# A change to a kernel

A Trainium2 kernel in raw Bass. Each change is traced through the code before it is run; then its result is given, and at the end why.

## The inputs

The reference program's inputs, by name, type and shape:

~~~text
L0_attn_x: float32 [16, 1024, 256]
L0_attn_W_qkv: float32 [256, 768]
L0_attn_b_qkv: float32 [768]
L0_attn_W_proj: float32 [256, 256]
L0_attn_b_proj: float32 [256]
L0_ffn_W_r: float32 [256, 256]
L0_ffn_W_k: float32 [256, 256]
L0_ffn_W_v: float32 [256, 256]
L0_ffn_mu_r: float32 [256]
L0_ffn_mu_k: float32 [256]
~~~

## The kernel

This version passes the check below. Parts that the changes do not touch are left out, as marked.

~~~python
from contextlib import ExitStack
import numpy as np
import concourse.bass as bass
import concourse.mybir as mybir
F32 = mybir.dt.float32
BF16 = mybir.dt.bfloat16
ALU = mybir.AluOpType
ACT = mybir.ActivationFunctionType
P = 128
B, T, C = 16, 1024, 256
H, HS = 16, 16
EPS = 1e-5
CC = C // P
TT = T // P
CH = 256
CT = CH // P
NCH = T // CH
G = 4
NG = H // G
QC = 512
NQC = T // QC
KQ = QC // P
TERMS_Q = (0, 0, 0, 1, 1, 2)
TERMS_K = (0, 1, 2, 0, 1, 0)
NT = len(TERMS_Q)
KR = NT * HS
NP = 3
VW = HS + 1
VPAD = 32 - VW
NEG = -1e30
SCALE = HS ** -0.5
class Event:
    def __init__(self, sem, value):
        self.sem, self.value = sem, value
class Counter:
    def __init__(self, sem):
        self.sem, self.value = sem, 0
    def bump(self, by):
        self.value += by
        return Event(self, self.value)
    def now(self):
        return Event(self, self.value)
class Queue:
    def __init__(self):
        self.ops, self.reached = [], {}
    def wait(self, *events):
        for e in events:
            if e is not None and self.reached.get(e.sem, 0) < e.value:
                self.reached[e.sem] = e.value
                self.ops.append(lambda eng, s=e.sem.sem, v=e.value: eng.wait_ge(s, v))
    def do(self, make, after=(), sig=None, by=1):
        self.wait(*after)
        if sig is None:
            self.ops.append(make)
            return None
        self.ops.append(lambda eng, s=sig.sem: make(eng).then_inc(s, by))
        return sig.bump(by)
    def play(self, eng):
        for op in self.ops:
            op(eng)
def macaron(nc, x, w_r, w_k, w_v, mu_r, mu_k, w_qk, b_qk, w_vv, b_v, w_p, b_p, rope_c, rope_s, out, nb=B):
    ctx = ExitStack()
    with ctx:
        def sb(name, shape, dt=F32):
            return ctx.enter_context(nc.sbuf_tensor(name, shape, dt))
        def counter(name):
            return Counter(ctx.enter_context(nc.semaphore(name)))
        XR = 3
        RS = 3
        x_sb = sb("x_sb", [P, XR, TT, C])
        xt_sb = sb("xt_sb", [P, 2, CT, C])
        xn_sb = sb("xn_sb", [P, 2, CC, CH + 1])
        dif_sb = sb("dif_sb", [P, 2, CC, CH])
        xk_sb = sb("xk_sb", [P, CC, CH])
        ka_sb = sb("ka_sb", [P, 2, CC, CH])
        st_sb = sb("st_sb", [P, 2, CT, 6])
        mv_sb = sb("mv_sb", [P, 2, CT, 2])
        rs_sb = sb("rs_sb", [P, 2, CT])
        mhalf_sb = sb("mhalf_sb", [P, CT])
        qb_sb = sb("qb_sb", [P, 2, 2, CH])
        sw_sb = sb("sw_sb", [P, 2, 2, CH])
        part_sb = sb("part_sb", [P, NP, 4, T], BF16)
        v_sb = sb("v_sb", [P, 2, TT, H * VW + VPAD])
        qr_sb = sb("qr_sb", [P, RS, G, T], BF16)
# ... lines 85 to 93 stand in the diff
        wr_sb = sb("wr_sb", [P, CC, C])
        wk_sb = sb("wk_sb", [P, CC, C])
        wv_sb = sb("wv_sb", [P, CC, C])
        wqk_sb = sb("wqk_sb", [P, CC, 2 * C])
        wvv_sb = sb("wvv_sb", [P, CC, C])
        wp_sb = sb("wp_sb", [P, NG, C])
        mur_sb = sb("mur_sb", [P, CC])
        muk_sb = sb("muk_sb", [P, CC])
        bqk_sb = sb("bqk_sb", [P, 4])
# ... lines 103 to 113 stand in the diff
        x_in = [[counter(f"x_in{r}_{c}") for c in range(NCH)] for r in range(XR)]
        x_out = [[counter(f"x_out{r}_{c}") for c in range(NCH)] for r in range(XR)]
# ... lines 116 to 121 stand in the diff
        pe_dense = counter("pe_dense")
        act_exp = counter("act_exp")
        act_dense = counter("act_dense")
        dve_max = counter("dve_max")
        dve_dense = counter("dve_dense")
        pool_mask = counter("pool_mask")
        pool_dense = counter("pool_dense")
        setup = counter("setup")
        setup_dve = counter("setup_dve")
        pe, act, dve, pool, sp = (Queue() for _ in range(5))
        def chunked(w):
            return w.rearrange("(c p) n -> p c n", p=P)
        ev_zero = pool.do(lambda e: e.memset(wp_sb[:, :, :], 0.0), sig=setup)
        const_loads = [
            (wr_sb[:, :, :], chunked(w_r)), (wk_sb[:, :, :], chunked(w_k)), (wv_sb[:, :, :], chunked(w_v)),
            (wqk_sb[:, :, :], chunked(w_qk)), (wvv_sb[:, :, :], chunked(w_vv)),
            (mur_sb[:, :], mu_r), (muk_sb[:, :], mu_k), (bqk_sb[:, :], b_qk),
            (bv_sb[:, :], b_v.broadcast_to([P, C])), (cos_sb[:, :], rope_c), (sin_sb[:, :], rope_s),
        ]
        def load_x(b, c):
            r = b % XR
            src = x[b].rearrange("(t p) c -> p t c", p=P)[:, c * CT:(c + 1) * CT, :]
            return sp.do(lambda e: e.dma_start(x_sb[:, r, c * CT:(c + 1) * CT, :], src),
                         after=[x_out[r][c].now()], sig=x_in[r][c], by=16)
        x_ready = {}
        for c in range(NCH):
            x_ready[0, c] = load_x(0, c)
        for dst, src in const_loads:
            sp.do(lambda e, d=dst, s=src: e.dma_start(d, s), sig=consts, by=16)
        sp.wait(ev_zero)
        for g in range(NG):
            for j in range(G):
                h = G * g + j
                sp.do(lambda e, g=g, j=j, h=h: e.dma_start(wp_sb[32 * j:32 * j + HS, g, :], w_p[h * HS:(h + 1) * HS, :]),
                      sig=consts, by=16)
        sp.do(lambda e: e.dma_start(wp_sb[HS:HS + 1, 0, :], b_p), sig=consts, by=16)
        ev_const = consts.now()
        for b in range(1, min(nb, XR)):
            for c in range(NCH):
# ... lines 161 to 186 stand in the diff
                ev = dve.do(lambda e, t=t: e.bn_stats(st_sb[:, s, t, :], x_sb[:, r, c * CT + t, :]),
# ... lines 188 to 229 stand in the diff
        def by_half(ap):
            return ap.rearrange("p (t n) -> p t n", t=CT)
        last_xn = {}
        def ffn_chunk(b, c, s, finish=None):
# ... lines 234 to 291 stand in the diff
        FFN_STEPS = 10
        def qkv_chunk(b, c, s):
            ev_xt = yield from layernorm(b, c, s)
            ev_xn = transposed(s, ev_xt)
            yield
            biased, turned = [], []
            for n in range(2):
                ev = product([(halves(m), [(wqk_sb[:, cc, (2 * n + m) * P:(2 * n + m + 1) * P],
                                            xn_sb[:, s, cc, 1:CH + 1]) for cc in range(CC)]) for m in range(2)], [ev_xn])
# ... lines 301 to 309 stand in the diff
                        sig=swapped[n], by=16)
                biased.append(eb)
                turned.append(es)
# ... lines 313 to 326 stand in the diff
            sin = sin_sb[:, cols].rearrange("p (o n) -> p o n", o=1).broadcast_to([P, 2, CH])
            q = [qb_sb[:, n, :, :] for n in range(2)]
            w = [sw_sb[:, n, :, :] for n in range(2)]
            part = [[part_sb[:, i, 2 * n:2 * n + 2, cols] for i in range(NP)] for n in range(2)]
            ev1, ev2, ev3, ev4, ev5, ev6 = [{} for _ in range(6)]
            def turn(n):
                ev1[n] = pool.do(lambda e: e.tensor_tensor(q[n], q[n], cos, ALU.mult), after=[biased[n], turned[n]],
                                 sig=pool_dense)
                ev2[n] = dve.do(lambda e: e.tensor_tensor(w[n], w[n], sin, ALU.mult), after=[turned[n]], sig=dve_dense)
# ... lines 336 to 345 stand in the diff
            def middle(n):
# ... lines 347 to 354 stand in the diff
                if step < len(todo):
                    todo[step](0)
                if step > 0:
                    todo[step - 1](1)
                yield
        QKV_STEPS = 14
        def proj_chunk(b, c):
# ... lines 362 to 374 stand in the diff
                    active.append(chunks[started])
                    started, progress = started + 1, 0
                for g in list(active):
                    if next(g, "end") == "end":
                        active.remove(g)
                    else:
                        yield
                progress += 1
        def store(b, c):
            r = b % XR
            dst = out[b].rearrange("(t p) c -> p t c", p=P)[:, c * CT:(c + 1) * CT, :]
            sp.do(lambda e: e.dma_start(dst, x_sb[:, r, c * CT:(c + 1) * CT, :]), after=[x_ready[b, c]],
                  sig=x_out[r][c], by=16)
            if b + XR < nb:
# ... lines 389 to 402 stand in the diff
        def gather_rows(n):
# ... lines 404 to 410 stand in the diff
                        dst[t * HS:(t + 1) * HS, slot, :, :], part_sb[base:base + 64, part, tile, :]),
# ... lines 412 to 483 stand in the diff
            b, g, qc, kb, width, buf, ready = tick
# ... lines 485 to 499 stand in the diff
        def run(gen, n=None):
            while n is None or n > 0:
                if gen is None or next(gen, "end") == "end":
                    return
                if n is not None:
                    n -= 1
        def attention_tick(n, qc, kb, before, fill):
            b, g = divmod(n, NG)
            slot = n % RS
            buf = count["tick"] % 2
            count["tick"] += 1
            skip = max(0, kb - KQ * qc) * P
            width = QC - skip
            q0 = qc * QC + skip
            later = None
            for j in range(G):
                u = count["score"]
                count["score"] += 1
# ... lines 518 to 532 stand in the diff
                ready = pool.do(lambda e: e.affine_select(out=diag, in_=diag, compare_op=ALU.is_ge, fill=0.0, base=0,
                                                          pattern=[[0, G], [1, P]], channel_multiplier=-1),
                                after=[e2], sig=pool_mask)
            return (b, g, qc, kb, width, buf, ready), later
        def due(now, start, stop, steps):
            return max(0, min(steps, -(-steps * (now + 1 - start) // (stop - start))))
        run(first_ffn(0, alone=True))
        run(qkv(0, alone=True))
        gather_rows(0)
        gather_rows(1)
        run(max_units(0))
        n_groups = nb * NG
        ticks = [(qc, kb) for qc in range(NQC) for kb in range(KQ * (qc + 1))]
        NTK = len(ticks)
        GATHER_AT = 6
        before, later = None, None
        for b in range(nb):
            streams = []
            if b > 0:
                streams.append([projection(b - 1), NCH, 3, 7, 0])
                streams.append([second_ffn(b - 1), NCH * FFN_STEPS, 7, NG * NTK - 1, 0])
            if b + 1 < nb:
                streams.append([first_ffn(b + 1), NCH * FFN_STEPS, 0, NTK + GATHER_AT - 3, 0])
                streams.append([qkv(b + 1), NCH * QKV_STEPS, NTK + GATHER_AT - 2, 2 * NTK + GATHER_AT, 0])
            for g in range(NG):
                n = b * NG + g
                maxima = [max_units(n + 1), MAX_STEPS, 0] if n + 1 < n_groups else None
                for k, (qc, kb) in enumerate(ticks):
                    at = g * NTK + k
                    if k == GATHER_AT and n + 2 < n_groups:
                        gather_rows(n + 2)
                    def fill(p, at=at, k=k):
                        run(later, 1)
                        if maxima is not None:
                            goal = due(k * G + p, 0, (NTK - 1) * G, MAX_STEPS)
                            run(maxima[0], goal - maxima[2])
                            maxima[2] = goal
                        for st in streams:
                            goal = due(at * G + p, st[2] * G, st[3] * G, st[1])
                            run(st[0], goal - st[4])
                            st[4] = goal
                    before, nl = attention_tick(n, qc, kb, before, fill)
                    if nl is not None:
                        run(later)
                        later = nl
                if maxima is not None:
                    run(maxima[0])
            for st in streams:
                run(st[0])
        run(later)
        run(pv(before))
        run(projection(nb - 1))
        run(second_ffn(nb - 1, alone=True))
        for r in range(XR):
            for c in range(NCH):
                sp.wait(x_out[r][c].now())
        block = ctx.enter_context(nc.Block())
        @block.tensor
        def _(eng):
            pe.play(eng)
        @block.scalar
        def _(eng):
            act.play(eng)
        @block.vector
        def _(eng):
            dve.play(eng)
        @block.gpsimd
        def _(eng):
            pool.play(eng)
        @block.sync
        def _(eng):
            sp.play(eng)
def rope_tables():
    pos = np.arange(T, dtype=np.float32)[:, None]
    i = np.arange(1, HS // 2 + 1, dtype=np.float32)[None]
    theta = (np.float32(1.0) / np.float32(10000.0) ** (np.float32(2.0) * (i - np.float32(1.0)) / np.float32(HS))).astype(np.float32)
    ang = (pos * theta).astype(np.float32)
    cos, sin = np.cos(ang).T, np.sin(ang).T
    signed = np.stack([-sin, sin])
    cos = np.broadcast_to(cos[None, None, :, None, :], (2, 2, HS // 2, G, T))
    signed = np.broadcast_to(signed[None, :, :, None, :], (2, 2, HS // 2, G, T))
    return (np.ascontiguousarray(cos.reshape(P, T), dtype=np.float32),
            np.ascontiguousarray(signed.reshape(P, T), dtype=np.float32))
def kernel(L0_attn_x, L0_attn_W_qkv, L0_attn_b_qkv, L0_attn_W_proj, L0_attn_b_proj, L0_ffn_W_r, L0_ffn_W_k,
# ... lines 617 to 620 left out
    w = np.asarray(L0_attn_W_qkv).reshape(C, 2, 2, G, 3, HS // 2, 2)
    bq = np.asarray(L0_attn_b_qkv).reshape(2, 2, G, 3, HS // 2, 2)
    w_qk = w[:, :, :, :, 0:2].transpose(0, 4, 1, 2, 6, 5, 3).reshape(C, 2 * C)
    b_qk = bq[:, :, :, 0:2].transpose(3, 0, 1, 5, 4, 2).reshape(4, P).T
    w_v = np.asarray(L0_attn_W_qkv).reshape(C, H, 3, HS)[:, :, 2].reshape(C, C)
    b_v = np.asarray(L0_attn_b_qkv).reshape(H, 3, HS)[:, 2].reshape(1, C)
    rope_c, rope_s = rope_tables()
    arrays = {
        "x": x,
        "w_r": np.asarray(L0_ffn_W_r).T, "w_k": np.asarray(L0_ffn_W_k).T, "w_v": np.asarray(L0_ffn_W_v).T,
        "mu_r": np.asarray(L0_ffn_mu_r).reshape(CC, P).T, "mu_k": np.asarray(L0_ffn_mu_k).reshape(CC, P).T,
# ... lines 632 to 642 left out
~~~

## The check

Each version is built for the chip and then run in the instruction-level simulator with its race detector on. The run must end, and the outputs must be finite and agree with the reference within bounds. A version can fail by a data race, a semaphore race, a deadlock, NaN or inf, wrong values, a read of memory that it has not written, or a refusal by the build. The simulator fills memory that was never written with NaN and refuses most reads of bytes that still belong to an earlier tile. The race detector takes semaphore waits and drains, with what follows from them, as order. Queue order serves between TensorE's matmuls and transposes, except in the row-tile case below; on another engine it does not order a compute instruction's write after an earlier compute instruction's read, whatever the distance. It also counts as data races, when nothing orders them, two engines on one PSUM bank and 32-partition quadrant, reads included; two matmuls from different row tiles of one tiling mode into one bank and quadrant; and two Pool instructions in which different Q7 cores both read or both write the same 16 partitions, the cores being counted from each operand's start partition. A wait on an engine's compute instruction covers its earlier compute instructions. Most reads of SBUF or PSUM bytes last written under another tensor's name are refused, padding included.

## Change 1, to the kernel above

~~~diff
--- before.py
+++ after.py
@@ -85,9 +85,10 @@
         kr_sb = sb("kr_sb", [P, RS, G, T], BF16)
         pt_sb = sb("pt_sb", [P, 2, G, QC])
         yt_sb = sb("yt_sb", [P, 2, QC])
-        den_sb = sb("den_sb", [P, QC])
+        den_sb = sb("den_sb", [P, 2, G * QC // P])
+        rden_sb = sb("rden_sb", [P, QC])
         yn_sb = sb("yn_sb", [P, NG, T])
-        mx_sb = sb("mx_sb", [P, 2, G * TT])
+        mx_sb = sb("mx_sb", [P, 2, 2, G * TT])
         mres_sb = sb("mres_sb", [P, 2, G * TT])
         mp_sb = sb("mp_sb", [P, 2, NP, G * TT], BF16)
         mt_sb = sb("mt_sb", [P, 2, P], BF16)
@@ -103,11 +104,11 @@
         bv_sb = sb("bv_sb", [P, C])
         cos_sb = sb("cos_sb", [P, T])
         sin_sb = sb("sin_sb", [P, T])
-        mask_sb = sb("mask_sb", [P, T], BF16)
+        mask_sb = sb("mask_sb", [P, 2, QC], BF16)
         id_sb = sb("id_sb", [P, P])
         idb_sb = sb("idb_sb", [P, P], BF16)
         ps_s = ctx.enter_context(nc.psum_tensor("ps_s", [P, 2, QC], F32))
-        ps_m = ctx.enter_context(nc.psum_tensor("ps_m", [P, 2, T], F32))
+        ps_m = ctx.enter_context(nc.psum_tensor("ps_m", [P, 4, QC], F32))
         ps_y = ctx.enter_context(nc.psum_tensor("ps_y", [P, QC], F32))
         ps_d = ctx.enter_context(nc.psum_tensor("ps_d", [P, QC], F32))
         consts = counter("consts")
@@ -116,6 +117,8 @@
         swapped = [counter("swapped_q"), counter("swapped_k")]
         rows_in = [counter(f"rows_in{r}") for r in range(RS)]
         mrows_in = [counter(f"mrows_in{r}") for r in range(RS)]
+        den_out = [counter("den_out0"), counter("den_out1")]
+        den_in = [counter("den_in0"), counter("den_in1")]
         pe_score = counter("pe_score")
         pe_maxs = counter("pe_maxs")
         pe_pv = counter("pe_pv")
@@ -161,26 +164,26 @@
                 x_ready[b, c] = load_x(b, c)
         pool.do(lambda e: e.memset(id_sb[:, :], 0.0), sig=setup)
         pool.do(lambda e: e.memset(idb_sb[:, :], 0.0), sig=setup)
-        ev_mz = pool.do(lambda e: e.memset(mask_sb[:, :], 0.0), sig=setup)
+        ev_mz = pool.do(lambda e: e.memset(mask_sb[:, :, :], 0.0), sig=setup)
         pool.wait(ev_mz)
         for t in (id_sb, idb_sb):
             pool.do(lambda e, t=t: e.affine_select(out=t[:, :], in_=t[:, :], compare_op=ALU.not_equal, fill=1.0,
                                                    base=0, pattern=[[-1, P]], channel_multiplier=1), sig=setup)
-        pool.do(lambda e: e.affine_select(out=mask_sb[:, T - P:T], in_=mask_sb[:, T - P:T], compare_op=ALU.is_ge,
+        pool.do(lambda e: e.affine_select(out=mask_sb[:, 1, QC - P:QC], in_=mask_sb[:, 1, QC - P:QC], compare_op=ALU.is_ge,
                                           fill=NEG, base=0, pattern=[[-1, P]], channel_multiplier=1), sig=setup)
+        dve.do(lambda e: e.memset(rden_sb[:, :], 1.0), sig=setup_dve)
         ev_ones = dve.do(lambda e: e.memset(kr_sb[KR:KR + NP, :, :, :], 1.0), sig=setup_dve)
         pool.do(lambda e: e.memset(mhalf_sb[:, :], -0.5), sig=setup)
         ev_setup = pool.do(lambda e: e.memset(v_sb[:, :, :, :], 1.0), sig=setup)
         ev_wv = dve.do(lambda e: e.tensor_scalar(wv_sb[:, :, :], wv_sb[:, :, :], 0.25, None, ALU.mult),
                        after=[ev_const], sig=setup_dve)
         for q in (pe, act, dve, pool):
-            q.wait(ev_const, ev_setup)
+            q.wait(ev_const, ev_setup, ev_ones)
         pe.wait(ev_wv)
-        readers = {}
-        def used(name, event):
-            readers.setdefault(name, []).append(event)
-        def claim(*names):
-            return [e for n in names for e in readers.pop(n, ())]
+        sp.wait(ev_ones)
+        done = {}
+        def last(*step):
+            return done.get(step)
         def layernorm(b, c, s):
             r = b % XR
             for t in range(CT):
@@ -188,42 +191,43 @@
                             after=[x_ready[b, c]], sig=dve_dense)
             for t in range(CT):
                 ev_mv = dve.do(lambda e, t=t: e.bn_aggr(mv_sb[:, s, t, :], st_sb[:, s, t, :]),
-                               after=[ev] + claim(("mv", s)), sig=dve_dense)
+                               after=[ev, last("rstd", s)], sig=dve_dense)
             yield
             ev = pool.do(lambda e: e.tensor_scalar(rs_sb[:, s, :], mv_sb[:, s, :, 1], EPS, None, ALU.add),
-                         after=[ev_mv] + claim(("rs", s)), sig=pool_dense)
-            used(("mv", s), ev)
+                         after=[ev_mv, last("normed", s)], sig=pool_dense)
+            done["rstd", s] = ev
             ev = pool.do(lambda e: e.tensor_tensor(rs_sb[:, s, :], rs_sb[:, s, :], mhalf_sb[:, :], ALU.pow),
                          after=[ev], sig=pool_dense)
             yield
             for t in range(CT):
                 ev_xt = dve.do(lambda e, t=t: e.tensor_scalar(
                     xt_sb[:, s, t, :], x_sb[:, r, c * CT + t, :], mv_sb[:, s, t, 0:1], rs_sb[:, s, t:t + 1],
-                    ALU.subtract, ALU.mult), after=[ev] + claim(("xt", s)), sig=dve_dense)
-            used(("rs", s), ev_xt)
+                    ALU.subtract, ALU.mult), after=[ev, last("transposed", s), last("x_added", s)], sig=dve_dense)
+            done["normed", s] = ev_xt
             yield
             return ev_xt
         def transposed(s, ev_xt, ev_carry=None):
-            pe.wait(ev_xt, *claim("ps_d"))
+            pe.wait(ev_xt, last("dense_out"))
             for cc in range(CC):
                 for t in range(CT):
-                    last = (cc, t) == (CC - 1, CT - 1)
+                    final = (cc, t) == (CC - 1, CT - 1)
                     ev = pe.do(lambda e, cc=cc, t=t: e.transpose(
                         ps_d[:, cc * CH + t * P:cc * CH + (t + 1) * P], xt_sb[:, s, t, cc * P:(cc + 1) * P],
-                        id_sb[:, :]), sig=pe_dense if last else None)
-            used(("xt", s), ev)
+                        id_sb[:, :]), sig=pe_dense if final else None)
+            done["transposed", s] = ev
             e2 = act.do(lambda e: e.activation(xn_sb[:, s, :, 1:CH + 1],
                                                ps_d[:, :].rearrange("p (c n) -> p c n", c=CC), ACT.Copy),
-                        after=[ev, ev_carry] + claim(("xn", s)), sig=act_dense)
-            used("ps_d", e2)
+                        after=[ev, ev_carry, last("mixed", s), last("carried", s), last("v_made", s)],
+                        sig=act_dense)
+            done["dense_out",] = e2
             return e2
         def product(parts, after):
-            pe.wait(*after, *claim("ps_d"))
+            pe.wait(*after, last("dense_out"))
             for n, (cols, pairs) in enumerate(parts):
                 for k, (l, r) in enumerate(pairs):
-                    last = n == len(parts) - 1 and k == len(pairs) - 1
+                    final = n == len(parts) - 1 and k == len(pairs) - 1
                     ev = pe.do(lambda e, cols=cols, l=l, r=r, k=k, m=len(pairs): e.matmul(
-                        ps_d[:, cols], l, r, start=(k == 0), stop=(k == m - 1)), sig=pe_dense if last else None)
+                        ps_d[:, cols], l, r, start=(k == 0), stop=(k == m - 1)), sig=pe_dense if final else None)
             return ev
         def halves(n):
             return slice(n * CH, (n + 1) * CH)
@@ -234,58 +238,57 @@
             r = b % XR
             ev_xt = yield from layernorm(b, c, s)
             if c == 0:
-                ev_carry = pool.do(lambda e: e.memset(xn_sb[:, s, :, 0:1], 0.0), after=claim(("xn", s)), sig=pool_dense)
+                ev_carry = pool.do(lambda e: e.memset(xn_sb[:, s, :, 0:1], 0.0), after=[last("mixed", s)], sig=pool_dense)
             else:
                 sp_, ev_prev = last_xn[b]
                 ev_carry = pool.do(lambda e: e.tensor_copy(xn_sb[:, s, :, 0:1], xn_sb[:, sp_, :, CH:CH + 1]),
-                                   after=[ev_prev] + claim(("xn", s)), sig=pool_dense)
-                used(("xn", sp_), ev_carry)
+                                   after=[ev_prev, last("mixed", s)], sig=pool_dense)
+                done["carried", sp_] = ev_carry
             ev_xn = transposed(s, ev_xt, ev_carry)
             last_xn[b] = (s, ev_xn)
             yield
             cur, prev = xn_sb[:, s, :, 1:CH + 1], xn_sb[:, s, :, 0:CH]
             ev_d = pool.do(lambda e: e.tensor_tensor(dif_sb[:, s, :, :], cur, prev, ALU.subtract),
-                           after=[ev_xn, ev_carry] + claim(("dif", s)), sig=pool_dense)
+                           after=[ev_xn, ev_carry, last("r_made", s)], sig=pool_dense)
             yield
             for cc in range(CC):
                 ev_xk = dve.do(lambda e, cc=cc: e.scalar_tensor_tensor(
                     out=xk_sb[:, cc, :], in0=dif_sb[:, s, cc, :], scalar=muk_sb[:, cc:cc + 1],
-                    in1=xn_sb[:, s, cc, 0:CH], op0=ALU.mult, op1=ALU.add), after=[ev_d] + claim("xk"), sig=dve_dense)
+                    in1=xn_sb[:, s, cc, 0:CH], op0=ALU.mult, op1=ALU.add), after=[ev_d, last("k_made")], sig=dve_dense)
             for cc in range(CC):
                 ev_xr = dve.do(lambda e, cc=cc: e.scalar_tensor_tensor(
                     out=dif_sb[:, s, cc, :], in0=dif_sb[:, s, cc, :], scalar=mur_sb[:, cc:cc + 1],
                     in1=xn_sb[:, s, cc, 0:CH], op0=ALU.mult, op1=ALU.add), after=[ev_xk], sig=dve_dense)
-            used(("xn", s), ev_xr)
-            used(("xn", s), ev_d)
+            done["mixed", s] = ev_xr
             yield
             ev = product([(halves(m), [(wk_sb[:, cc, m * P:(m + 1) * P], xk_sb[:, cc, :]) for cc in range(CC)])
                           for m in range(CC)], [ev_xk])
-            used("xk", ev)
+            done["k_made",] = ev
             ev_relu = act.do(lambda e: e.activation(ka_sb[:, s, :, :], by_half(ps_d[:, :]), ACT.Relu),
-                             after=[ev] + claim(("ka", s)), sig=act_dense)
-            used("ps_d", ev_relu)
+                             after=[ev, last("kv_made", s)], sig=act_dense)
+            done["dense_out",] = ev_relu
             yield
             ev_ka = act.do(lambda e: e.activation(ka_sb[:, s, :, :], ka_sb[:, s, :, :], ACT.Square),
                            after=[ev_relu], sig=act_dense)
             ev = product([(halves(t), [(dif_sb[:, s, cc, t * P:(t + 1) * P], wr_sb[:, cc, :]) for cc in range(CC)])
                           for t in range(CT)], [ev_xr])
-            used(("dif", s), ev)
+            done["r_made", s] = ev
             ev_th = act.do(lambda e: e.activation(xt_sb[:, s, :, :], by_half(ps_d[:, :]), ACT.Tanh, scale=0.5),
-                           after=[ev] + claim(("xt", s)), sig=act_dense)
-            used("ps_d", ev_th)
+                           after=[ev, last("transposed", s)], sig=act_dense)
+            done["dense_out",] = ev_th
             yield
             ev = product([(halves(t), [(ka_sb[:, s, cc, t * P:(t + 1) * P], wv_sb[:, cc, :]) for cc in range(CC)])
                           for t in range(CT)], [ev_ka])
-            used(("ka", s), ev)
+            done["kv_made", s] = ev
             ev_u = dve.do(lambda e: e.scalar_tensor_tensor(
                 out=xt_sb[:, s, :, :], in0=xt_sb[:, s, :, :], scalar=1.0, in1=by_half(ps_d[:, :]),
                 op0=ALU.add, op1=ALU.mult), after=[ev, ev_th], sig=dve_dense)
-            used("ps_d", ev_u)
+            done["dense_out",] = ev_u
             yield
             xc = x_sb[:, r, c * CT:(c + 1) * CT, :]
             x_ready[b, c] = pool.do(lambda e: e.tensor_tensor(xc, xc, xt_sb[:, s, :, :], ALU.add),
                                     after=[ev_u, x_ready[b, c]], sig=pool_dense)
-            used(("xt", s), x_ready[b, c])
+            done["x_added", s] = x_ready[b, c]
             if finish is not None:
                 finish(b, c)
             yield
@@ -301,9 +304,9 @@
                 for m in range(2):
                     eb = act.do(lambda e, m=m, n=n: e.activation(
                         qb_sb[:, n, m, :], ps_d[:, halves(m)], ACT.Identity, bias=bqk_sb[:, 2 * n + m:2 * n + m + 1]),
-                        after=[ev] + claim(("qb", n)), sig=act_dense)
-                used("ps_d", eb)
-                sp.wait(eb, *claim(("sw", n)))
+                        after=[ev, last("low_made", n)], sig=act_dense)
+                done["dense_out",] = eb
+                sp.wait(eb, last("turned", n))
                 for q in range(4):
                     es = sp.do(lambda e, n=n, q=q: e.dma_start(
                         sw_sb[32 * q:32 * q + 32, n, :, :], qb_sb[32 * (q ^ 1):32 * (q ^ 1) + 32, n, :, :]),
@@ -313,14 +316,14 @@
                 yield
             ev = product([(halves(t), [(xn_sb[:, s, cc, 1 + t * P:1 + (t + 1) * P], wvv_sb[:, cc, :])
                                        for cc in range(CC)]) for t in range(CT)], [ev_xn])
-            used(("xn", s), ev)
+            done["v_made", s] = ev
             for t in range(CT):
                 dst = v_sb[:, b % 2, c * CT + t, 0:H * VW].rearrange("p (h w) -> p h w", w=VW)[:, :, 0:HS]
                 v_ready[b] = dve.do(lambda e, t=t, dst=dst: e.tensor_tensor(
                     dst, ps_d[:, halves(t)].rearrange("p (h d) -> p h d", d=HS),
                     bv_sb[:, :].rearrange("p (h d) -> p h d", d=HS), ALU.add),
-                    after=[ev] + claim(("v", b % 2)), sig=dve_dense)
-            used("ps_d", v_ready[b])
+                    after=[ev, last("pv", b % 2)], sig=dve_dense)
+            done["dense_out",] = v_ready[b]
             yield
             cols = slice(c * CH, (c + 1) * CH)
             cos = cos_sb[:, cols].rearrange("p (o n) -> p o n", o=1).broadcast_to([P, 2, CH])
@@ -336,10 +339,10 @@
             def add(n):
                 ev3[n] = dve.do(lambda e: e.tensor_tensor(q[n], q[n], w[n], ALU.add), after=[ev1[n], ev2[n]],
                                 sig=dve_dense)
-                used(("sw", n), ev3[n])
+                done["turned", n] = ev3[n]
             def high(n):
                 ev4[n] = act.do(lambda e: e.activation(part[n][0], q[n], ACT.Copy),
-                                after=[ev3[n]] + claim("part_act"), sig=act_dense)
+                                after=[ev3[n], last("all_gathered")], sig=act_dense)
             def rest(n):
                 ev5[n] = pool.do(lambda e: e.tensor_tensor(q[n], q[n], part[n][0], ALU.subtract), after=[ev4[n]],
                                  sig=pool_dense)
@@ -347,8 +350,8 @@
                 ev6[n] = act.do(lambda e: e.activation(part[n][1], q[n], ACT.Copy), after=[ev5[n]], sig=act_dense)
             def low(n):
                 ev = pool.do(lambda e: e.tensor_tensor(part[n][2], q[n], part[n][1], ALU.subtract),
-                             after=[ev6[n]] + claim("part_pool"), sig=pool_dense)
-                used(("qb", n), ev)
+                             after=[ev6[n], last("all_gathered")], sig=pool_dense)
+                done["low_made", n] = ev
                 parts_ready[b] = parts_ready.get(b, []) + [ev4[n], ev6[n], ev]
             todo = [turn, add, high, rest, middle, low]
             for step in range(len(todo) + 1):
@@ -362,13 +365,13 @@
             r = b % XR
             ev = product([(halves(t), [(yn_sb[:, g, (c * CT + t) * P:(c * CT + t + 1) * P], wp_sb[:, g, :])
                                        for g in range(NG)]) for t in range(CT)], y_ready[b])
-            used("yn", ev)
+            done["projected",] = ev
             xc = x_sb[:, r, c * CT:(c + 1) * CT, :]
             x_ready[b, c] = dve.do(lambda e: e.tensor_tensor(xc, xc, by_half(ps_d[:, :]), ALU.add),
                                    after=[ev, x_ready[b, c]], sig=dve_dense)
-            used("ps_d", x_ready[b, c])
-            yield
-        def overlap(chunks, lag):
+            done["dense_out",] = x_ready[b, c]
+            yield
+        def staggered(chunks, lag):
             active, started, progress = [], 0, lag
             while active or started < len(chunks):
                 if progress >= lag and started < len(chunks):
@@ -389,14 +392,14 @@
                 x_ready[b + XR, c] = load_x(b + XR, c)
         def first_ffn(b, alone=False):
             chunks = [ffn_chunk(b, c, c % 2 if alone else 0) for c in range(NCH)]
-            return overlap(chunks, 5 if alone else FFN_STEPS)
+            return staggered(chunks, 5 if alone else FFN_STEPS)
         def qkv(b, alone=False):
-            return overlap([qkv_chunk(b, c, c % 2 if alone else 0) for c in range(NCH)], 10)
+            return staggered([qkv_chunk(b, c, c % 2 if alone else 0) for c in range(NCH)], 10)
         def second_ffn(b, alone=False):
             chunks = [ffn_chunk(b, c, c % 2 if alone else 1, store) for c in range(NCH)]
-            return overlap(chunks, 5 if alone else FFN_STEPS)
+            return staggered(chunks, 5 if alone else FFN_STEPS)
         def projection(b):
-            return overlap([proj_chunk(b, c) for c in range(NCH)], 1)
+            return staggered([proj_chunk(b, c) for c in range(NCH)], 1)
         v_ready, parts_ready, y_ready = {}, {}, {}
         rows_ready, mrows_ready = {}, {}
         count = {"score": 0, "maxs": 0, "tick": 0, "y": 0}
@@ -404,7 +407,7 @@
             b, g = divmod(n, NG)
             slot, m, base = n % RS, g // 2, 64 * (g % 2)
             assert len(parts_ready[b]) == 6 * NCH
-            sp.wait(*parts_ready[b], *claim(("rows", slot)))
+            sp.wait(*parts_ready[b], last("scores", slot))
             for dst, tile, terms in ((kr_sb, 2 + m, TERMS_K), (qr_sb, m, TERMS_Q)):
                 for t, part in enumerate(terms):
                     ev = sp.do(lambda e, dst=dst, tile=tile, t=t, part=part: e.dma_start(
@@ -412,72 +415,78 @@
                         sig=rows_in[slot], by=16)
             rows_ready[n] = ev
             if g == NG - 1:
-                used("part_act", ev)
-                used("part_pool", ev)
+                done["all_gathered",] = ev
         MAX_ORDER = [i for k in range(TT // 2) for i in (TT - 1 - k, k)]
         def max_units(n):
             slot, two = n % RS, n % 2
             for i in MAX_ORDER:
                 for j in range(G):
-                    u = count["maxs"]
-                    count["maxs"] += 1
-                    width = (i + 1) * P
-                    pe.wait(rows_ready[n], *claim(("ps_m", u % 2)))
-                    for k0 in range(0, width, QC):
-                        k1 = min(width, k0 + QC)
-                        ev = pe.do(lambda e, u=u, i=i, j=j, k0=k0, k1=k1: e.matmul(
-                            ps_m[:, u % 2, k0:k1], qr_sb[0:KR, slot, j, i * P:(i + 1) * P],
-                            kr_sb[0:KR, slot, j, k0:k1], start=True, stop=True),
-                            sig=pe_maxs if k1 == width else None)
-                    e2 = dve.do(lambda e, u=u, i=i, j=j, width=width: e.tensor_tensor_reduce(
-                        ps_m[:, u % 2, 0:width], ps_m[:, u % 2, 0:width], mask_sb[:, T - width:T], 1.0, -3e38,
-                        ALU.add, ALU.max, mx_sb[:, two, j * TT + i:j * TT + i + 1]),
-                        after=[ev] + claim(("mx", two)), sig=dve_max)
-                    used(("ps_m", u % 2), e2)
-                    yield
+                    for piece in range(i // KQ + 1):
+                        u = count["maxs"] % 4
+                        count["maxs"] += 1
+                        k0 = piece * QC
+                        width = min(QC, (i + 1) * P - k0)
+                        pe.wait(rows_ready[n], last("max_taken", u))
+                        ev = pe.do(lambda e, u=u, i=i, j=j, k0=k0, width=width: e.matmul(
+                            ps_m[:, u, 0:width], qr_sb[0:KR, slot, j, i * P:(i + 1) * P],
+                            kr_sb[0:KR, slot, j, k0:k0 + width], start=True, stop=True), sig=pe_maxs)
+                        m0 = QC - width if k0 + width == (i + 1) * P else 0
+                        done["max_taken", u] = dve.do(lambda e, u=u, i=i, j=j, piece=piece, width=width, m0=m0, diag=(k0 + width == (i + 1) * P): e.tensor_tensor_reduce(
+                            ps_m[:, u, 0:width], ps_m[:, u, 0:width],
+                            mask_sb[:, 1, m0:QC] if diag else mask_sb[:, 0, 0:width], 1.0, -3e38,
+                            ALU.add, ALU.max, mx_sb[:, two, piece, j * TT + i:j * TT + i + 1]),
+                            after=[ev, last("max_parts", two)], sig=dve_max)
+                        yield
+            late = [mx_sb[:, two, piece, :].rearrange("p (j i) -> p j i", i=TT)[:, :, KQ:TT] for piece in range(2)]
+            e1 = dve.do(lambda e: e.tensor_tensor(late[0], late[0], late[1], ALU.max), after=[dve_max.now()], sig=dve_max)
             hi, mid, lo = (mp_sb[:, two, i, :] for i in range(NP))
-            e1 = dve.do(lambda e: e.tensor_scalar(hi, mx_sb[:, two, :], -1.0, None, ALU.mult),
-                        after=[dve_max.now()] + claim(("mp", two)), sig=dve_max)
-            e1 = dve.do(lambda e: e.scalar_tensor_tensor(out=mres_sb[:, two, :], in0=mx_sb[:, two, :], scalar=-1.0,
+            e1 = dve.do(lambda e: e.tensor_scalar(hi, mx_sb[:, two, 0, :], -1.0, None, ALU.mult),
+                        after=[e1, last("max_transposed", two)], sig=dve_max)
+            e1 = dve.do(lambda e: e.scalar_tensor_tensor(out=mres_sb[:, two, :], in0=mx_sb[:, two, 0, :], scalar=-1.0,
                                                          in1=hi, op0=ALU.mult, op1=ALU.subtract), after=[e1], sig=dve_max)
-            used(("mx", two), e1)
+            done["max_parts", two] = e1
             e1 = dve.do(lambda e: e.tensor_copy(mid, mres_sb[:, two, :]), after=[e1], sig=dve_max)
             ev_mp = dve.do(lambda e: e.tensor_tensor(lo, mres_sb[:, two, :], mid, ALU.subtract), after=[e1], sig=dve_max)
             yield
             nrow = NP * G * TT
             mt_ps = ps_d[:, 0:P // 2].bitcast(BF16)
             ev = pe.do(lambda e: e.transpose(mt_ps[0:nrow, :], mp_sb[:, two, :, :].rearrange("p i n -> p (i n)"),
-                                             idb_sb[:, :]), after=[ev_mp] + claim("ps_d"), sig=pe_dense)
-            used(("mp", two), ev)
+                                             idb_sb[:, :]), after=[ev_mp, last("dense_out")], sig=pe_dense)
+            done["max_transposed", two] = ev
             e2 = act.do(lambda e: e.activation(mt_sb[0:nrow, two, :], mt_ps[0:nrow, :], ACT.Copy),
-                        after=[ev] + claim(("mt", two)), sig=act_dense)
-            used("ps_d", e2)
+                        after=[ev, last("max_rows", two)], sig=act_dense)
+            done["dense_out",] = e2
             mrows_ready[n] = sp.do(lambda e: e.dma_start(
                 qr_sb[KR:KR + NP, slot, :, :].rearrange("o j (i q) -> o (j i) q", q=P), mt_sb[0:nrow, two, :]),
                 after=[e2], sig=mrows_in[slot], by=16)
-            used(("mt", two), mrows_ready[n])
-            yield
-        MAX_STEPS = G * TT + 2
+            done["max_rows", two] = mrows_ready[n]
+            yield
+        MAX_STEPS = G * sum(i // KQ + 1 for i in range(TT)) + 2
+        NORM_WAIT = 3
         def normalise(b, g, qc, ev_pv):
             k = count["y"] % 2
             count["y"] += 1
-            e1 = act.do(lambda e: e.activation(yt_sb[:, k, :], ps_y[:, :], ACT.Copy), after=[ev_pv] + claim(("yt", k)),
-                        sig=act_dense)
-            used("ps_y", e1)
+            e1 = act.do(lambda e: e.activation(yt_sb[:, k, :], ps_y[:, :], ACT.Copy),
+                        after=[ev_pv, last("normalised", k)], sig=act_dense)
+            done["y_out",] = e1
+            spread = sp.do(lambda e: e.dma_start(den_sb[:, k, :], yt_sb[HS:HS + 32 * (G - 1) + 1:32, k, :]),
+                           after=[e1, last("gathered_back", k)], sig=den_out[k], by=16)
             def later():
+                for _ in range(NORM_WAIT):
+                    yield
+                e2 = dve.do(lambda e: e.reciprocal(den_sb[:, k, :], den_sb[:, k, :]), after=[spread], sig=dve_dense)
+                back = sp.do(lambda e: e.dma_start(rden_sb[0:32 * (G - 1) + 1:32, :], den_sb[:, k, :]),
+                             after=[e2, last("normalised_any")], sig=den_in[k], by=16)
+                done["gathered_back", k] = back
+                for _ in range(NORM_WAIT):
+                    yield
+                e3 = dve.do(lambda e: e.stream_shuffle(rden_sb[:, :], rden_sb[:, :], [0] * 32), after=[back],
+                            sig=dve_dense)
                 yield
-                e2 = dve.do(lambda e: e.stream_shuffle(den_sb[:, :], yt_sb[:, k, :], [HS] * 32),
-                            after=[e1] + claim("den"), sig=dve_dense)
-                yield
-                for piece in range(KQ):
-                    cols = slice(piece * P, (piece + 1) * P)
-                    e3 = dve.do(lambda e, cols=cols: e.reciprocal(den_sb[:, cols], den_sb[:, cols]), after=[e2],
-                                sig=dve_dense)
-                    yield
                 e4 = pool.do(lambda e: e.tensor_tensor(yn_sb[:, g, qc * QC:(qc + 1) * QC], yt_sb[:, k, :],
-                                                       den_sb[:, :], ALU.mult), after=[e3] + claim("yn"), sig=pool_dense)
-                used(("yt", k), e4)
-                used("den", e4)
+                                                       rden_sb[:, :], ALU.mult), after=[e3, last("projected")],
+                             sig=pool_dense)
+                done["normalised", k] = done["normalised_any",] = e4
                 y_ready[b] = [e4]
             return later()
         def pv(tick):
@@ -485,15 +494,14 @@
             last_kb = KQ * (qc + 1) - 1
             pe.wait(ready, v_ready[b])
             if kb == 0:
-                pe.wait(*claim("ps_y"))
+                pe.wait(last("y_out"))
             for j in range(G):
                 col = (G * g + j) * VW
                 ev = pe.do(lambda e, j=j, col=col: e.matmul(
                     ps_y[32 * j:32 * j + 32, QC - width:QC], v_sb[:, b % 2, kb, col:col + 32],
                     pt_sb[:, buf, j, 0:width], start=(kb == 0), stop=(kb == last_kb)),
                     sig=pe_pv if j == G - 1 else None)
-            used(("pt", buf), ev)
-            readers["v", b % 2] = [ev]
+            done["pt_read", buf] = done["pv", b % 2] = ev
             if kb == last_kb:
                 return normalise(b, g, qc, ev)
             return None
@@ -518,15 +526,15 @@
                 ev = pe.do(lambda e, j=j, u=u: e.matmul(
                     ps_s[:, u % 2, 0:width], kr_sb[0:KR + NP, slot, j, kb * P:(kb + 1) * P],
                     qr_sb[0:KR + NP, slot, j, q0:q0 + width], start=True, stop=True),
-                    after=[rows_ready[n], mrows_ready[n]] + claim(("ps_s", u % 2)), sig=pe_score)
+                    after=[rows_ready[n], mrows_ready[n], last("exp", u % 2)], sig=pe_score)
                 e2 = act.do(lambda e, j=j, u=u: e.activation(pt_sb[:, buf, j, 0:width], ps_s[:, u % 2, 0:width],
                                                              ACT.Exp, scale=SCALE),
-                            after=[ev] + claim(("pt", buf)), sig=act_exp)
-                used(("ps_s", u % 2), e2)
+                            after=[ev, last("pt_read", buf)], sig=act_exp)
+                done["exp", u % 2] = e2
                 if j == 2 and before is not None:
                     later = pv(before)
                 fill(j)
-            readers["rows", slot] = [ev]
+            done["scores", slot] = ev
             ready = e2
             if kb >= KQ * qc:
                 diag = pt_sb[:, buf, :, 0:P]
~~~

### Trace

**Step 1. Hunks in order.**
- Buffers: `den_sb` becomes [128, 2, 16], `rden_sb` [128, 512] is new, `mx_sb` gains a piece axis.
- `mask_sb` becomes [128, 2, 512]; `ps_m` becomes [128, 4, 512].
- Semaphores `den_out` and `den_in`, two each.
- Setup: mask indices, a `rden_sb` memset on VectorE, waits on `ev_ones`.
- `used`/`claim` lists become a `done` dictionary read by `last(...)`, in layernorm, transpose, product, FFN, QKV, projection and gather.
- `overlap` is renamed `staggered`.
- `max_units` works on pieces of at most 512 columns; `MAX_STEPS` changes.
- `normalise` spreads the denominators by DMA, inverts them, returns them, then shuffles.
- `pv` and the scores use `done`.

**Step 2. Space.** The old tensors come to 212,232 bytes per partition: the `x_sb` to `sw_sb` group 51,368, `part_sb` 24,576, `v_sb` 18,368, `qr_sb` and `kr_sb` 49,152, `pt_sb` 16,384, `yt_sb` 4,096, `den_sb` 2,048, `yn_sb` 16,384, the max tensors 1,408, weights and `wp_sb` 16,384, biases and tables 9,248, mask and identities 2,816. `rden_sb` takes the old 2,048; the new `den_sb` adds 128 and `mx_sb` 256, giving 212,616. The Trainium skill on SBUF puts about 208 KiB, 212,992 bytes, as usable. Rounding each tensor to 32 bytes adds about 120; to 64 bytes about 376, about the limit. It fits, narrowly. PSUM remains 2 + 4 + 1 + 1 = 8 banks.

**Step 3. Does one remembered event replace a list of readers safely?**
- `ps_d`: every product, transpose and max transpose waits `last("dense_out")`, and its evacuation is emitted in the same step and overwrites that key. Where two instructions evacuate, the later one is stored and covers the earlier.
- `xn_sb`: the ScalarE write waits `mixed`, `carried` and `v_made`. `ev_d` is no longer listed, but `ev_xk` waits it and `ev_xr` waits `ev_xk`, so `mixed` follows `ev_d`. The Q and K products precede `v_made` on TensorE.
- `mv_sb`: `bn_aggr` waits the Pool reader and its own `bn_stats` event, which is later on VectorE than the previous normalising read.
- `xt_sb`: `ev_xt` waits `transposed` and `x_added`. With lag 5 and ten steps, chunk c+2 (same s) starts only after chunk c's tenth step, so the key already holds c's event.
- `qb_sb`: QKV chunk c+1 starts after ten steps and writes `qb_sb` at its fifth, past chunk c's fourteenth, so `low_made` is set.
- `dif_sb`, `xk_sb`, `ka_sb`, `sw_sb`, `mt_sb`, `mp_sb` each wait their last reader.

No lost reader appears here.

**Step 4. `part_sb`: `done["all_gathered",] = ev` names only the fourth group's DMA.** QKV for b+1 starts at tick 16 with four steps a tick, and `high` is its tenth step, so it is emitted in tick 18. `gather_rows` for g = 3 is emitted at the beginning of tick 18. Do the g = 2 gathers, on another semaphore, get covered? TensorE waits `rows_ready` of that group in the first `max_units` step of tick 12, and ScalarE waits later TensorE events before `high`. Covered.

**Step 5. Max pieces.** For i = 0: one piece, width 128, diagonal, `m0` = 384, the triangular block. For i = 3: one piece, width 512, `m0` = 0. For i = 4: piece 0 has width 512 against zero `mask_sb[:, 0]`; piece 1 has width 128 with `m0` = 384. For i = 7: both pieces are 512, the second masked. Each matmul stays in one bank. `u` cycles 0 to 3, and TensorE waits `last("max_taken", u)`, the VectorE read four pieces earlier.

Is an unwritten `mx_sb` column read? Piece 1 is written only for i of 4 and above, and `late` slices `KQ:TT`, 4 to 7. Piece 0 is written for every i. The merge waits `dve_max.now()`, and `hi` waits the merge. Reuse of `two` waits `max_parts`, the last reader. The merge has both inputs in SBUF and the reduction one tensor in PSUM, both legal on VectorE.

Steps are 4·(4 + 8) = 48 units, plus two yields: 50 = `MAX_STEPS`. The goal is reached at fill 44, before the group ends. The deferred lambdas bind `u`, `k0`, `width`, `m0`, `piece` and `diag` as defaults.

**Step 6. Shape of the denominator transfer.** `yt_sb[16:113:32, k, :]` gives partitions 16, 48, 80, 112: [4, 512], 2048 elements. `den_sb[:, k, :]` is [128, 16], also 2048. Head j fills partitions 32j to 32j+31 in order, and the return reverses it into rows 0, 32, 64, 96. Partitions step in dim 0 only, which is what the Trainium skill on DMA requires of the SBUF side. Unequal shapes with equal counts appear already in the `mt_sb` to `qr_sb` transfer. Whether the builder takes a stepped partition slice is not shown on the page; it is a residual doubt.

**Step 7. Is `rden_sb` ever read unwritten?** The shuffle reads all 128 partitions while the DMA fills four. The memset of 1.0 precedes `ev_ones` on VectorE, and `sp.wait(ev_ones)` covers it before any return DMA. The in-place mask `[0] * 32` copies row 0 of each quadrant over its rows, row 0 onto itself. Row 16 of group 0 becomes den times 1/den, the one that `b_p` needs.

**Step 8. Ordering round the transfer.** `spread` waits `e1` and `gathered_back` for k. `e2` waits `spread`. `back` waits `e2` and the latest multiply, `normalised_any`. `e3` waits `back`; `e4` waits `e3`. The next write of `yt_sb[k]` waits `normalised` for k, which follows `spread` through e2, back and e3. Semaphores are per k, and the next increment of each is issued only after the earlier waits passed: `den_out[k]` after `gathered_back`, `den_in[k]` after `normalised_any`. An intermediate count therefore cannot serve two transfers.

**Step 9. Timing of `later`.** It takes eight calls: three yields, then the reciprocal and return in the fourth, two more yields, shuffle in the seventh, multiply in the eighth. The last `pv` of batch b−1 is emitted at tick 0 of b, so ticks 1 and 2 supply exactly eight calls. Does projection read `y_ready` too early? Its first step is due at tick 3, fill 0, after the multiply. The other direction: projection's fourth step comes at now = 24, tick 6 fill 0; the first new `yn_sb` write comes at tick 6 fill 3, so `projected` is already the last chunk. At the end `run(pv(before))` drains before `projection(nb - 1)`.

**Step 10. Deadlock.** Every wait, including those put on the sync queue, names an event emitted earlier, so no cycle can form, although the sync queue may stall.

**Step 11. Weighing.** No fault was found. The riskiest new access is the shuffle of `rden_sb`, closed by `after=[back]` together with `after=[e2, last("normalised_any")]` and `sp.wait(ev_ones)`. The remaining doubts are builder acceptance of the stepped slices and the tight SBUF total. The forecast is a pass.

Verdict before the run: it passes the check (chance of passing: 84 in 100).

### Result

The version passed the check.

## Why change 1 passed

A near version was refused by the build:

~~~text
AssertionError: ran out of SBUF while allocating tensor mask_sb (dt.bfloat16[128, 2, 512]); need 2048B, have 864B (base=228480, top=229344)
  line 648, in kernel: macaron(nc, out=out, nb=x.shape[0], **aps)
  line 108, in macaron: mask_sb = sb("mask_sb", [P, 2, QC], BF16)
  line 65, in sb: return ctx.enter_context(nc.sbuf_tensor(name, shape, dt))
~~~

From that version to this one:

~~~diff
--- before.py
+++ after.py
@@ -88,5 +88,4 @@
         den_sb = sb("den_sb", [P, 2, G * QC // P])
         rden_sb = sb("rden_sb", [P, QC])
-        rdb_sb = sb("rdb_sb", [P, QC])
         yn_sb = sb("yn_sb", [P, NG, T])
         mx_sb = sb("mx_sb", [P, 2, 2, G * TT])
@@ -173,4 +172,5 @@
         pool.do(lambda e: e.affine_select(out=mask_sb[:, 1, QC - P:QC], in_=mask_sb[:, 1, QC - P:QC], compare_op=ALU.is_ge,
                                           fill=NEG, base=0, pattern=[[-1, P]], channel_multiplier=1), sig=setup)
+        dve.do(lambda e: e.memset(rden_sb[:, :], 1.0), sig=setup_dve)
         ev_ones = dve.do(lambda e: e.memset(kr_sb[KR:KR + NP, :, :, :], 1.0), sig=setup_dve)
         pool.do(lambda e: e.memset(mhalf_sb[:, :], -0.5), sig=setup)
@@ -179,6 +179,7 @@
                        after=[ev_const], sig=setup_dve)
         for q in (pe, act, dve, pool):
-            q.wait(ev_const, ev_setup)
+            q.wait(ev_const, ev_setup, ev_ones)
         pe.wait(ev_wv)
+        sp.wait(ev_ones)
         done = {}
         def last(*step):
@@ -476,14 +477,13 @@
                 e2 = dve.do(lambda e: e.reciprocal(den_sb[:, k, :], den_sb[:, k, :]), after=[spread], sig=dve_dense)
                 back = sp.do(lambda e: e.dma_start(rden_sb[0:32 * (G - 1) + 1:32, :], den_sb[:, k, :]),
-                             after=[e2, last("broadcast")], sig=den_in[k], by=16)
+                             after=[e2, last("normalised_any")], sig=den_in[k], by=16)
                 done["gathered_back", k] = back
                 for _ in range(NORM_WAIT):
                     yield
-                e3 = dve.do(lambda e: e.stream_shuffle(rdb_sb[:, :], rden_sb[:, :], [0] * 32),
-                            after=[back, last("normalised_any")], sig=dve_dense)
-                done["broadcast",] = e3
+                e3 = dve.do(lambda e: e.stream_shuffle(rden_sb[:, :], rden_sb[:, :], [0] * 32), after=[back],
+                            sig=dve_dense)
                 yield
                 e4 = pool.do(lambda e: e.tensor_tensor(yn_sb[:, g, qc * QC:(qc + 1) * QC], yt_sb[:, k, :],
-                                                       rdb_sb[:, :], ALU.mult), after=[e3, last("projected")],
+                                                       rden_sb[:, :], ALU.mult), after=[e3, last("projected")],
                              sig=pool_dense)
                 done["normalised", k] = done["normalised_any",] = e4
~~~

The closest limit is SBUF space. This version declares `rden_sb = sb("rden_sb", [P, QC])` and no separate buffer for the shuffle's output. The shuffle works in place: `e.stream_shuffle(rden_sb[:, :], rden_sb[:, :], [0] * 32)`.

The near version also had `rdb_sb = sb("rdb_sb", [P, QC])`, 512 × 4 = 2,048 bytes per partition. Its build stopped at `mask_sb`: 2,048 bytes needed, 864 left between base 228480 and top 229344.

Without `rdb_sb` the base there is 226,432. `mask_sb` then ends at 228,480, `id_sb` (512) at 228,992 and `idb_sb` (256) at 229,248. That leaves 96 bytes.

The deciding limit is the message's top. It lies 32 bytes below 224 KiB, and the skill page on SBUF gives 224 KiB active less a 16 KiB descriptor scratch.

Working in place means that the returning DMA must not overwrite `rden_sb` while the Pool multiply still reads it. `back` therefore waits `last("normalised_any")`, where the near version waited `last("broadcast")`. The shuffle waits `back`, and the multiply waits `e3`. What the near version would have done after the build is not run.

On a chip. No chip run of this version is shown, and a pass in the simulator leaves that open.

The trace in hindsight. Steps 2, 7 and 8 decided it: the space total and the order around the in-place shuffle. 

Recounted: the tensors come to 212,616 bytes. The near version's tensors before `mask_sb` come to 211,848; with 16,384 of scratch that is 228,232, so the message's base includes 248 bytes of rounding and reserve whose split is not printed. Step 2's narrow fit is confirmed, with 96 bytes to spare. Steps 5 and 9 recount to 48 units plus two yields, 50 steps, and eight calls.

The pass settles the stepped-partition slices of step 6 for the builder and the simulator. Step 11 names the shuffle as the riskiest access and keeps the tight space as a doubt; the near version failed on the latter.

To carry over. When a change adds a full-width buffer to a kernel whose SBUF is almost full, add up every tensor in bytes against the usable limit. If a buffer is saved by working in place, check that its next writer waits for the last reader of the result.
